# A change to a kernel

A Trainium2 kernel in raw Bass. Each change is traced through the code before it is run; then its result is given, and at the end why.

## The inputs

From the reference program:

~~~python
kernel_name = 'mk_vit_tower_d4_tok_img1024_r4_341d21'
~~~

The reference program's inputs, by name, type and shape:

~~~text
x: float32 [16, 3, 96, 96]
L0_tok_ln1_w: float32 [768]
L0_tok_ln1_b: float32 [768]
L0_tok_lin_w: float32 [768, 256]
L0_tok_lin_b: float32 [256]
L0_tok_ln2_w: float32 [256]
L0_tok_ln2_b: float32 [256]
L0_tok_pos_embedding: float32 [1, 37, 256]
L0_tok_cls_token: float32 [1, 1, 256]
L0_attn_qkv_w: float32 [768, 256]
L0_attn_qkv_b: float32 [768]
L0_attn_proj_w: float32 [256, 256]
L0_attn_proj_b: float32 [256]
L0_attn_rel_pos_emb: float32 [511, 256]
L0_ffn_Ws: float32 [256, 8]
L0_ffn_bs: float32 [8]
L0_ffn_Wg: float32 [8, 256, 688]
L0_ffn_Wu: float32 [8, 256, 688]
L0_ffn_Wd: float32 [8, 688, 256]
L1_attn_Wq: float32 [256, 256]
L1_attn_Wk: float32 [256, 256]
L1_attn_Wv: float32 [256, 256]
L1_attn_Wo: float32 [256, 256]
L1_attn_lq1: float32 [8]
L1_attn_lk1: float32 [8]
L1_attn_lq2: float32 [8]
L1_attn_lk2: float32 [8]
L1_attn_rms_w: float32 [16]
L1_ffn_gate_w: float32 [16, 256]
L1_ffn_expert_bias: float32 [16]
L1_ffn_w1: float32 [16, 256, 256]
L1_ffn_w2: float32 [16, 256, 256]
L1_ffn_w3: float32 [16, 256, 256]
L1_ffn_sw1: float32 [256, 256]
L1_ffn_sw2: float32 [256, 256]
L1_ffn_sw3: float32 [256, 256]
L2_attn_Wq: float32 [256, 1024]
L2_attn_Wk: float32 [256, 1024]
L2_attn_Wv: float32 [256, 1024]
L2_attn_Wo: float32 [1024, 256]
L2_attn_null_k: float32 [1, 16, 1, 64]
L2_attn_null_v: float32 [1, 16, 1, 64]
L2_attn_logit_scale: float32 [16]
L2_ffn_router_weight: float32 [64, 256]
L2_ffn_expert_bias: float32 [64]
L2_ffn_w1: float32 [64, 256, 128]
L2_ffn_w2: float32 [64, 128, 256]
L2_ffn_sw1: float32 [512, 256]
L2_ffn_sw2: float32 [256, 512]
L3_attn_Wq: float32 [256, 256]
L3_attn_Wv: float32 [256, 256]
L3_attn_Wo: float32 [256, 256]
L3_attn_Wg: float32 [256, 256]
L3_attn_beta: float32 [16]
L3_attn_ln_gamma: float32 [256]
L3_attn_ln_beta: float32 [256]
L3_ffn_gate_w: float32 [256, 16]
L3_ffn_gate_b: float32 [16]
L3_ffn_w1: float32 [16, 256, 352]
L3_ffn_b1: float32 [16, 352]
L3_ffn_w3: float32 [16, 256, 352]
L3_ffn_b3: float32 [16, 352]
L3_ffn_w2: float32 [16, 352, 256]
L3_ffn_b2: float32 [16, 256]
L3_ffn_sw1: float32 [256, 704]
L3_ffn_sb1: float32 [704]
L3_ffn_sw3: float32 [256, 704]
L3_ffn_sb3: float32 [704]
L3_ffn_sw2: float32 [704, 256]
L3_ffn_sb2: float32 [256]
~~~

## The kernel

This version passes the check below. Parts that the changes do not touch are left out, as marked.

~~~python
from contextlib import ExitStack
import numpy as np
import concourse.bass as bass
from concourse import mybir
ALU = mybir.AluOpType
ACT = mybir.ActivationFunctionType
AX = mybir.AxisListType
F32 = mybir.dt.float32
F32R = mybir.dt.float32r
BF16 = mybir.dt.bfloat16
P = 128
B, T, D = 16, 37, 256
N = B * T
HN = N // 2
NPAD = 640
TT = NPAD // P
PB = B * (T - 1)
HP = PB // 2
PD = 768
PK = PD // P
KD = D // P
H = 16
OFFSETS = 2 * T - 1
EPS = 1e-5
BANK = 512
MASKED = -1.0e30
SENTINEL = -3.0e38
TAKEN = -2.0e38
LAMBDA_INIT = 0.8 - 0.6 * float(np.exp(-0.3 * 12))
RING = 4
CAPACITY = 2 * ((512 * 6 + 63) // 64)
# ... lines 32 to 34 left out
        self.chunks = H * dv // P
# ... lines 36 to 43 left out
        self.at = sum(len(a.steps) for a in before)
        self.groups_at = sum(a.groups for a in before)
ATT = []
for dv_, keys_, subs_ in ((16, T, 1), (16, T, 2), (64, T + 1, 1)):
    ATT.append(AttentionPlan(dv_, keys_, subs_, list(ATT)))
class ExpertPlan:
    def __init__(self, e, k, f, shared, glu, bias, before):
# ... lines 51 to 56 left out
        self.chunks = self.whole + self.tails
# ... lines 58 to 60 left out
        self.peeled = peeled
        self.segments = [(0, peeled, False)]
        for start, end, final in ((peeled, self.whole, not self.tails), (self.whole, self.chunks, True)):
            looped = max(0, end - start - (1 if final else 0)) // RING * RING
            if looped:
                self.segments.append((start, looped, True))
            if end - start - looped > 0:
                self.segments.append((start + looped, end - start - looped, False))
        self.ungated = [-(-max(0, self.shared_chunks - s) // RING) for s in range(RING)]
        self.up_cols = (4 if glu else 2) * P
# ... lines 71 to 73 left out
        self.at = sum(2 * m.chunks for m in before)
# ... lines 75 to 78 left out
MOE = []
for fields_ in ((8, 2, 688, 0, True, False), (16, 4, 256, 256, True, False),
                (64, 6, 128, 512, False, False), (16, 2, 352, 704, True, True)):
    MOE.append(ExpertPlan(*fields_, list(MOE)))
E_ALL = sum(m.e for m in MOE)
W_MAX = max(m.width for m in MOE)
class NormPlan:
    def __init__(self, n, src, out, after, cols=N, kc=KD, ones="mean_d", w=None, b=None):
        self.n, self.src, self.out, self.after, self.cols = n, src, out, after, cols
        self.kc, self.ones, self.w, self.b = kc, ones, w, b
        self.hc = cols // 2
        self.tiles = [(t, min(P, cols - t * P)) for t in range(TT)]
        self.pieces = [(0, 0, self.hc, 7, 0), (1, self.hc, 3 * P - self.hc, 7, self.hc),
                       (1, 3 * P, cols - 3 * P, 6, P)]
def packed(fields):
    at, out = 0, {}
    for name, width in fields:
        out[name] = (at, width)
        at += width
    return out, at
CONSTS, CONSTS_W = packed([
    ("ident", P), ("mean_d", P), ("mean_pd", P), ("eps", 8), ("head16", 8), ("head64", 2), ("sub", 2), ("shift", 104),
    ("stack37", H), ("stack38", H), ("causal37", T), ("causal38", T + 1)])
VECS, VECS_W = packed([
# ... lines 103 to 105 left out
    ("sb2", 2), ("router_b", E_ALL)])
WEIGHTS_LO, WEIGHTS_LO_W = packed([("lin", PK * D), ("qkv0", KD * 3 * D), ("o0", KD * D),
                                   ("qkv1", KD * 3 * D), ("o1", KD * D)])
WEIGHTS_2, WEIGHTS_2_W = packed([("qkv2", KD * 3 * 1024), ("o2", 8 * D)])
WEIGHTS_3, WEIGHTS_3_W = packed([("qkv3", KD * 3 * D), ("o3", KD * D)])
def vit_tower(nc, ins, out, last_stage=99):
    ctx = ExitStack()
    with ctx:
        sems = {}
        def sem(name):
            if name not in sems:
                sems[name] = ctx.enter_context(nc.semaphore(name))
            return sems[name]
        def sb(name, shape):
            return ctx.enter_context(nc.sbuf_tensor(name, shape, F32))
        def over(name, shape, at):
            return nc.alloc_sbuf_tensor_at(name, shape, F32R, offset=arena_at + at)
        def spread(ap, axis, n):
            ap = ap.unsqueeze(axis)
            shape = list(ap.shape)
            shape[axis] = n
            return ap.broadcast_to(shape)
        ps = ctx.enter_context(nc.psum_tensor("ps", [P, 8, BANK], F32))
        consts = sb("consts", [P, CONSTS_W])
        vecs = sb("vecs", [P, VECS_W])
        weights = sb("weights", [P, max(WEIGHTS_LO_W, WEIGHTS_2_W, WEIGHTS_3_W)])
        router_w = sb("router_w", [P, KD, E_ALL])
        b2 = sb("b2", [H, D])
        h = sb("h", [P, KD, N])
        xn = sb("xn", [P, KD, NPAD])
        arena_at = nc.sbuf_base
        arena = sb("arena", [P, 8 * 2 * B * (T + 1)])
        x_hi, x_lo = (over(n, [P, KD, N], 4 * KD * N * i) for i, n in enumerate(("x_hi", "x_lo")))
        split = {}
        for glu, slots, cols in ((True, 2, 6 * P), (False, 4, 4 * P)):
            split[glu] = [over(f"{n}{slots}", [P, slots, HN], 4 * (2 * KD * N + slots * HN * i))
                          for i, n in enumerate(("hid_hi", "hid_lo"))]
            split[glu] += [over(f"{n}{slots}", [P, RING, cols], 4 * (2 * KD * N + 2 * slots * HN + RING * cols * i))
                           for i, n in enumerate(("w_hi", "w_lo"))]
        q_raw = sb("q_raw", [P, 8 * NPAD])
        v_raw = sb("v_raw", [P, 8 * B * (T + 1)])
        k_ring = sb("k_ring", [P, 2, B * (T + 1)])
        v_stack = sb("v_stack", [P, 4, H * 65])
        scores = sb("scores", [P, 2, H * (T + 1)])
        probs = sb("probs", [P, 2, H * 64])
        row_max = sb("row_max", [P, 2, H])
        probs_t = sb("probs_t", [P, 8 * 2 * T + 27])
        sums_r = sb("sums_r", [P, 2, H])
        att_out = sb("att_out", [P, H * 64])
        att_tmp = sb("att_tmp", [P, H * 16])
        bias0 = sb("bias0", [P, H, T])
        small = sb("small", [P, 96])
        std = sb("std", [P, TT])
        rstd = sb("rstd", [P, TT])
        rms = sb("rms", [P, B // 4 * H])
        act_scratch = sb("act_scratch", [P, 1])
        w_ring = sb("w_ring", [P, RING, W_MAX])
        g_ring = sb("g_ring", [P, RING, N])
        g_tail = sb("g_tail", [P, N])
        router = {n: sb(f"r_{n}", [P, TT, 72]) for n in ("raw", "logit", "hit", "gate")}
        top8 = sb("top8", [P, TT, 8])
        r_small = sb("r_small", [P, 3, TT])
        gates_t = sb("gates_t", [P, NPAD])
        chosen_t = sb("chosen_t", [P, NPAD])
        def const(name):
            at, w = CONSTS[name]
            return consts[:, at:at + w]
        def vec(name, i=0, n=1):
            at = VECS[name][0] + i
            return vecs[:, at:at + n]
        def region(fields, name, k):
            at, w = fields[name]
            return weights[:, at:at + w].rearrange("p (k n) -> p k n", k=k)
        att_w = {0: (region(WEIGHTS_LO, "qkv0", KD), region(WEIGHTS_LO, "o0", KD)),
                 1: (region(WEIGHTS_LO, "qkv1", KD), region(WEIGHTS_LO, "o1", KD)),
                 2: (region(WEIGHTS_2, "qkv2", KD), region(WEIGHTS_2, "o2", 8)),
# ... lines 182 to 201 left out
        def v_view(a):
            return v_raw[:, 0:a.chunks * B * a.keys].rearrange("p (m b s) -> p m b s", m=a.chunks, b=B)
        def k_view(a, slot):
            return k_ring[:, slot, 0:B * a.keys].rearrange("p (b s) -> p b s", b=B)
        def kblk_view(a):
            return arena[:, 0:H * B * a.keys].rearrange("p (m j b s) -> p m j b s", m=a.chunks, j=a.hpc, b=B)
        v_raw_free = v_raw[:, 2 * B * (T + 1):]
        def stack_view(a, slot):
            return v_stack[:, slot, 0:H * (a.dv + 1)].rearrange("p (h d) -> p h d", h=H)
        def stack_parts(a, p, r, odd):
            S, slot = a.keys, 2 * (p % 2)
            rows = slice(64 * odd, 64 * odd + S)
            if a.chunks == 2:
                src = ps[0:S, 4, :].rearrange("p (i h e d) -> p i h e d", i=2, e=2, d=a.dv)[:, :, :, odd, :]
                dst = v_stack[:, slot:slot + 2, 0:H * (a.dv + 1)].rearrange("p i (h e d) -> p i h e d", e=2, d=a.dv + 1)
                return src, dst[rows, :, :, odd, 0:a.dv]
            img, half = divmod(r, 2)
            src = ps[0:S, 4, :].rearrange("p (h e d) -> p h e d", e=2, d=a.dv)[:, :, odd, :]
            dst = stack_view(a, slot + img).rearrange("p (h e) d -> p h e d", e=2)
            return src, dst[rows, 4 * half:4 * half + 4, odd, 0:a.dv]
        def out_view(l, p):
            if l == 1:
                return g_ring[:, :, :].rearrange("p r n -> p (r n)")[:, p * D:(p + 1) * D]
            return att_out[:, 0:ATT[l].chunks * P]
        out_bank = {0: 7, 1: 6, 2: 2}
        def value_banks(l, s):
            return 5 + s % 2 if l == 0 else 5
        def stack_mask(a):
            return const("stack37" if a.keys == T else "stack38")
        gate_rows = {l: nc.dram_tensor(f"gate_rows{l}", [m.whole + H, N], F32, kind="Internal").ap()
                     for l, m in enumerate(MOE)}
        def chunk_walk(eng, m, body):
            for first, count, looped in m.segments:
                if looped:
                    with eng.Fori(0, count // RING) as i:
                        for j in range(RING):
                            body(i * RING + (first + j), first + j, i)
                else:
                    for c in range(first, first + count):
                        body(c, c, 0)
        norms = [NormPlan("patch", patches, None, ("patches_in1", 16), PB, PK, "mean_pd"),
                 NormPlan("embed", embed, None, ("embed_done", 4), PB)]
        for l in range(4):
            norms.append(NormPlan(f"att{l}", h, xn, ("h_embed", 1) if l == 0 else (f"h_moe{l - 1}", 4)))
            if l == 3:
                norms.append(NormPlan("ema", mixed, normed3, ("mixed", 1), w="gamma", b="ln_beta"))
            norms.append(NormPlan(f"moe{l}", h, xn, (f"h_att{l}", 4)))
        for at, s in enumerate(norms):
# ... lines 250 to 256 left out
        def _(sp):
# ... lines 258 to 268 left out
            for l, m in enumerate(MOE):
# ... lines 270 to 272 left out
                def load_weights(c, place, i):
                    slot = place % RING
                    sp.dma_start(w_ring[:, slot, 0:m.width], w_in[c]).then_inc(sem(f"w_in{slot}"), 16)
                def load_gate(c, place, i):
                    if place < m.whole:
                        slot = place % RING
                        row = gate_rows[l][bass.ds(c, 1), :].broadcast_to([P, N])
                        sp.dma_start(g_ring[:, slot, :], row).then_inc(sem(f"gate_in{slot}"), 16)
# ... lines 281 to 284 left out
                def load_next(c, place, i):
                    sp.wait_ge(sem("down_done"), m.at + i * (2 * RING) + 2 * (place - RING) + 2)
                    load_weights(c, place, i)
# ... lines 288 to 296 left out
                def stream(c, place, i):
                    if place >= max(RING, m.shared_chunks):
                        load_next(c, place, i)
                        load_gate(c, place, i)
                    if m.tails and place == m.peeled - 1:
                        for e in range(m.e):
                            r = m.tail_rows
                            row = gate_rows[l][m.shared_chunks + e:m.shared_chunks + e + 1, :].broadcast_to([r, N])
                            sp.dma_start(g_tail[e * r:(e + 1) * r, :], row).then_inc(sem(f"tail_in{l}"), 16)
# ... lines 306 to 316 left out
        def _(pe):
            def keep_busy(bank, n):
                busy = consts[:, 0:2 * P].bitcast(BF16)
                for _ in range(n):
                    pe.matmul(ps[:, bank, 0:BANK], busy[:, 0:P], busy, start=True, stop=True)
            def norm(s, filler=True):
                means(s)
                if filler:
                    keep_busy(3, 6)
                variances(s, filler)
            def means(s):
                for t in range(2):
                    pe.wait_ge(sem(s.after[0]), s.after[1] if s.src is not h else max(1, s.after[1] * (t + 1) // 2))
                    for k in range(s.kc):
                        mm = pe.matmul(ps[:, 4 + t, 0:s.hc], const(s.ones), s.src[:, k, t * s.hc:(t + 1) * s.hc],
                                       start=(k == 0), stop=(k == s.kc - 1))
                    mm.then_inc(sem("mean"), 1)
            def variances(s, filler=False):
                for t, rows in s.tiles:
                    if t in (0, 2):
# ... lines 337 to 344 left out
                for t, rows in s.tiles:
                    bank, col = (7, t * P) if t < 3 else (6, (t - 2) * P)
                    mm = pe.matmul(ps[:, bank, col:col + rows], rstd[0:rows, t:t + 1].broadcast_to([rows, P]),
                                   ident[0:rows, 0:rows], start=True, stop=True)
                    if t in (2, TT - 1):
                        mm.then_inc(sem("rstd_spread"), 1)
            def project(l, w, chunks):
                pe.wait_ge(sem(f"att_w{0 if l == 1 else l}"), 16)
                pe.wait_ge(sem(f"normed_att{l}"), 2)
                j = 0
                for m in range(3 * chunks):
                    for t in range(2):
                        if j >= 8:
                            pe.wait_ge(sem(f"proj_out{l}_{j % 2}"), (j - 8) // 2 + 1)
                        for k in range(KD):
                            mm = pe.matmul(ps[:, j % 8, 0:HN], w[:, k, m * P:(m + 1) * P],
                                           xn[:, k, t * HN:(t + 1) * HN], start=(k == 0), stop=(k == KD - 1))
                        mm.then_inc(sem(f"proj{l}"), 1)
                        j += 1
            def attention(l):
                a = ATT[l]
                w_qkv, w_o = att_w[l]
                project(l, w_qkv, a.chunks)
                kb, vv, S = kblk_view(a), v_view(a), a.keys
                pe.wait_ge(sem("q_pad"), l + 1)
                for par in range(2):
                    pe.wait_ge(sem(f"proj_out{l}_{par}"), 3 * a.chunks)
                keep_busy(2, 10 if l < 2 else 1)
                pe.wait_ge(sem(f"kblk_chunk_v{l}"), a.chunks)
                pe.wait_ge(sem(f"kblk_chunk_s{l}"), a.chunks)
                def score(s):
                    p, i = a.steps[s]
# ... lines 377 to 388 left out
                def stack(p, r):
                    if p * a.rounds + r >= 1:
                        pe.wait_ge(sem(f"stacked_even{l}"), p * a.rounds + r)
                        pe.wait_ge(sem(f"stacked_odd{l}"), p * a.rounds + r)
                    for n in range(4):
                        img, m = divmod(4 * r + n, a.chunks)
                        mm = pe.transpose(ps[0:S, 4, n * P:(n + 1) * P], vv[:, m, 2 * p + img, :], ident)
                    mm.then_inc(sem(f"stack{l}"), 1)
                def turn_out(g):
                    if l == 1:
                        pe.wait_ge(sem("rms_normed"), g + 1)
                    else:
                        pe.wait_ge(sem("summed"), a.at + g + 1)
                    if g:
                        pe.wait_ge(sem("out_copied"), a.groups_at + g)
                    for n in range(a.group):
                        for m in range(a.chunks):
                            dst = ps[:, out_bank[l] + n // 2 + m // 4, (2 * n % 4 + m % 4) * P:(2 * n % 4 + m % 4 + 1) * P]
                            mm = pe.transpose(dst, out_view(l, g * a.group + n)[:, m * P:(m + 1) * P], ident)
                    mm.then_inc(sem("turned"), 1)
                def turn_probs(s):
                    p, i = a.steps[s]
                    pe.wait_ge(sem("exped"), a.at + s + 1)
                    if s >= 1:
                        pe.wait_ge(sem("probs_copied"), a.at + s)
                    if l == 2 and s >= 2:
                        pe.wait_ge(sem("out_copied"), a.groups_at + s - 1)
                    for g in range(8):
                        mm = pe.transpose(ps[:, 2 + g // 4, (g % 4) * P:(g % 4 + 1) * P],
                                          probs[:, s % 2, g * P:(g + 1) * P], ident)
                    mm.then_inc(sem("probs_turned"), 1)
# ... lines 420 to 470 left out
            def output(l, w_o, chunks, src, after):
                pe.wait_ge(sem(after[0]), after[1])
                for t in range(2):
                    for m in range(KD):
                        for k in range(chunks):
                            mm = pe.matmul(ps[:, 4 + 2 * m + t, 0:HN], w_o[:, k, m * P:(m + 1) * P],
                                           src[:, k, t * HN:(t + 1) * HN], start=(k == 0), stop=(k == chunks - 1))
                        mm.then_inc(sem("out_proj"), 1)
            def route(l):
                m = MOE[l]
                pe.wait_ge(sem(f"normed_moe{l}"), 2)
                if l == 0:
                    pe.wait_ge(sem("router_w_in"), 32)
                for t in range(TT):
                    for k in range(KD):
                        mm = pe.matmul(ps[:, 0, t * m.e:(t + 1) * m.e], xn[:, k, t * P:(t + 1) * P],
                                       router_w[:, k, m.col:m.col + m.e], start=(k == 0), stop=(k == KD - 1))
                mm.then_inc(sem("logits"), 1)
            def turn_gates(l):
                m = MOE[l]
                pe.wait_ge(sem("gated"), l + 1)
                for n, src in enumerate([router["gate"], router["hit"]][:2 if l == 2 else 1]):
                    for t in range(TT):
                        mm = pe.transpose(ps[0:m.e, 2 * n + t // 4, (t % 4) * P:(t % 4 + 1) * P],
                                          src[:, t, 0:m.e], ident)
                mm.then_inc(sem("gates_turned"), 1)
# ... lines 497 to 500 left out
                def bank_of(place, t):
                    return 4 + 2 * t if m.glu else 4 + 2 * (place % 2) + t
                def split_product(dst, w_at, slot, xh, xl, first, last, **kw):
                    wh, wl = w_hi[:, slot, w_at:w_at + P], w_lo[:, slot, w_at:w_at + P]
                    pe.matmul(dst, wh, xh, start=first, stop=False, **kw)
                    pe.matmul(dst, wh, xl, start=False, stop=False, **kw)
                    return pe.matmul(dst, wl, xh, start=False, stop=last, **kw)
# ... lines 508 to 526 left out
                def down(place, i, t):
                    slot = place % RING
                    hid = (2 * place + t) % m.slots
                    if 2 * place + t == 0:
                        pe.wait_ge(sem("gates_ready"), l + 1)
                    pe.wait_ge(sem("hid_lo_done"), m.at + i * (2 * RING) + 2 * place + t + 1)
                    for d in range(KD):
                        mm = split_product(ps[:, 2 * d + t, 0:HN], m.up_cols + d * P, slot, hid_hi[:, hid, :],
                                           hid_lo[:, hid, :], place == 0,
                                           2 * place + t >= total - 2 and not m.bias, skip_group_check=True)
                    mm.then_inc(sem("down_done"), 1)
                def down_of(place, t, i):
                    u = 2 * place + t - m.lag
                    if u >= 0:
                        down(u // 2, i, u % 2)
                def body(c, place, i):
                    for t in range(2):
                        up(place, i, t)
                        if 2 * place + t == m.lag - 1:
                            turn_gates(l)
                        down_of(place, t, i)
# ... lines 548 to 592 left out
            for l in range(4):
# ... lines 594 to 598 left out
                else:
                    project(3, att_w[3][0], KD)
                    norm(norm_of["ema"], filler=False)
                    output(3, att_w[3][1], KD, mixed, ("ema_gated", 1))
                if last_stage < 2 * l + 2:
                    break
# ... lines 605 to 608 left out
        def _(act):
            loaded = [0]
            def load_table(func):
                if loaded[0]:
                    act.wait_ge(sem("table_loaded"), loaded[0])
                loaded[0] += 1
                act.activation(act_scratch[:, :], ident[:, 0:1], func).then_inc(sem("table_loaded"), 1)
            def norm(s, after=None):
                load_table(ACT.Sqrt)
                squares(s)
                deviations(s)
                if after is not None:
                    load_table(after)
            def squares(s):
                for t in range(2):
                    act.wait_ge(sem("centred"), s.at + t + 1)
                    cols = slice(t * s.hc, (t + 1) * s.hc)
                    act.activation(s.sq[:, :, cols], s.cen[:, :, cols], ACT.Square).then_inc(sem("square"), 1)
            def deviations(s):
                act.wait_ge(sem("var"), s.index + 1)
                rows = s.tiles[-1][1]
                act.activation(std[:, 0:TT - 1], ps[:, 6, 0:TT - 1], ACT.Sqrt, bias=eps_col)
                act.activation(std[0:rows, TT - 1:TT], ps[0:rows, 6, TT - 1:TT], ACT.Sqrt,
                               bias=eps_col[0:rows]).then_inc(sem("std"), 1)
            def from_proj(l, j):
                act.wait_ge(sem(f"proj{l}"), j + 1)
            def attention(l):
                a = ATT[l]
                S = a.keys
                if l == 0:
                    act.wait_ge(sem("q_bias_scaled"), 1)
                for j in range(0, 6 * a.chunks, 2):
                    kind, m = divmod(j // 2, a.chunks)
                    from_proj(l, j)
                    src = ps[:, j % 8, 0:HN]
                    imgs = src.rearrange("p (b s) -> p b s", b=B // 2)
                    done = sem(f"proj_out{l}_0")
                    if kind == 0 and l == 0:
                        act.activation(q_all[:, m, 0:HN], src, ACT.Identity, bias=small[:, m:m + 1],
                                       scale=0.25).then_inc(done, 1)
                    elif kind == 0 and l == 1:
                        if m == 0:
                            act.wait_ge(sem("sub_scaled"), 1)
                        act.activation(q_all[:, m, 0:HN], src, ACT.Identity, scale=small[:, 8:9])
                        act.activation(q_all[:, 2 + m, 0:HN], src, ACT.Identity, scale=small[:, 9:10]).then_inc(done, 1)
                    elif kind == 0:
                        if m == 0:
                            act.wait_ge(sem("logit_scale_ready"), 1)
                        act.activation(q_all[:, m, 0:HN], src, ACT.Identity, scale=small[:, 24 + m:25 + m]).then_inc(done, 1)
                    elif kind == 1:
                        if m >= 2:
                            act.wait_ge(sem(f"kblk_chunk_v{l}"), m - 1)
                            act.wait_ge(sem(f"kblk_chunk_s{l}"), m - 1)
                        bias = vec("k_b", m) if l == 0 else 0.0
                        act.activation(k_view(a, m % 2)[:, 0:B // 2, 0:T], imgs, ACT.Identity, bias=bias).then_inc(done, 1)
                    else:
                        bias = vec("v_b", m) if l == 0 else 0.0
                        act.activation(v_view(a)[:, m, 0:B // 2, 0:T], imgs, ACT.Identity, bias=bias).then_inc(done, 1)
                    if kind == 1:
                        act.wait_ge(sem(f"k_chunk{l}"), m + 1)
                        act.wait_ge(sem(f"proj_out{l}_0"), a.chunks + m + 1)
                        hm = const("head16" if a.dv == 16 else "head64")
                        heads = range(1, a.hpc, 3)
                        for jh in heads:
                            ins_ = act.activation(kblk_view(a)[:, m, jh], k_view(a, m % 2), ACT.Copy, scale=hm[:, jh:jh + 1])
                        ins_.then_inc(sem(f"kblk_chunk_s{l}"), 1)
                def stack_even(p, rounds):
                    for r in rounds:
                        act.wait_ge(sem(f"stack{l}"), p * a.rounds + r + 1)
                        if p >= 2:
                            act.wait_ge(sem("valued"), a.at + (p - 1) * a.subs)
                        src, dst = stack_parts(a, p, r, 0)
                        act.activation(dst, src, ACT.Copy).then_inc(sem(f"stacked_even{l}"), 1)
                def exponentials(s):
                    act.wait_ge(sem("shifted"), a.at + s + 1)
                    if s >= 2:
                        act.wait_ge(sem("probs_turned"), a.at + s - 1)
                    act.activation(probs[:, s % 2, :].rearrange("p (h k) -> p h k", h=H)[:, :, 0:S],
                                   scores[:, s % 2, 0:H * S].rearrange("p (h s) -> p h s", h=H),
                                   ACT.Exp).then_inc(sem("exped"), 1)
                act.wait_ge(sem("stack_ones"), l + 1)
                stack_even(0, range(a.rounds))
                exponentials(0)
                for s, (p, i) in enumerate(a.steps):
                    stacks = s + 1 < len(a.steps) and a.steps[s + 1][1] == 0
                    if s + 1 < len(a.steps):
                        exponentials(s + 1)
# ... lines 696 to 701 left out
                    src = ps[:, 2:4, :].rearrange("p b (g i t) -> p (b g) i t", g=4, i=2)
                    act.activation(pt, src[:, :, :, 0:T], ACT.Copy).then_inc(sem("probs_copied"), 1)
                    if l == 1 and s - 1 in a.turn_at:
                        root_mean_square(a.turn_at.index(s - 1))
                    if stacks:
# ... lines 707 to 715 left out
            def root_mean_square(g):
                act.wait_ge(sem("mean_square"), g + 1)
                act.activation(rms[:, :], rms[:, :], ACT.Sqrt).then_inc(sem("rms_ready"), 1)
            def copy_out(l, a, g):
                act.wait_ge(sem("turned"), a.groups_at + g + 1)
                for n in range(a.group):
                    p = g * a.group + n
                    bank = out_bank[l] + n // 2
                    src = ps[:, bank:bank + a.chunks // 4 + 1, :].rearrange("p b (m i t) -> p (b m) i t", m=4, i=2)
                    at = 2 * n % 4
                    src = src[:, at:at + a.chunks, :, 0:T]
                    dst = q_all[:, 0:a.chunks, 2 * p * T:2 * (p + 1) * T].rearrange("p m (i t) -> p m i t", i=2)
                    ins_ = act.activation(dst, src, ACT.Copy, scale=small[:, 10:11] if l == 1 else 1.0)
                ins_.then_inc(sem("out_copied"), 1)
            def route(l):
                m = MOE[l]
                if l == 2:
                    act.wait_ge(sem("logits"), l + 1)
                    src = ps[:, 0, 0:TT * m.e].rearrange("p (t e) -> p t e", t=TT)
                    act.activation(router["raw"][:, :, 0:m.e], src, ACT.Sigmoid).then_inc(sem("sigmoid2"), 1)
                else:
                    act.wait_ge(sem(f"raw_shifted{l}"), 1)
                    act.activation(router["gate"][:, :, 0:m.e], router["gate"][:, :, 0:m.e], ACT.Exp).then_inc(sem(f"raw_exp{l}"), 1)
            def split_weights(l, place, i):
                m = MOE[l]
                w_hi = split[m.glu][2]
                slot = place % RING
                act.wait_ge(sem(f"w_in{slot}"), i * 16 + 16 * (place // RING + 1 + m.weights_at[slot]))
                if place >= RING:
                    act.wait_ge(sem("down_done"), m.at + i * (2 * RING) + 2 * (place - RING) + 2)
                act.activation(w_hi[:, slot, 0:m.split_cols], w_ring[:, slot, 0:m.split_cols],
                               ACT.Copy).then_inc(sem("w_hi_done"), 1)
            def experts(l):
                m = MOE[l]
                func = ACT.Silu if m.glu else ACT.Gelu_apprx_tanh
                hid_hi = split[m.glu][0]
                def high_part(i, u):
                    unit = m.at + i * (2 * RING) + u
                    act.wait_ge(sem("hidden_done"), unit + 1)
                    if u >= m.slots:
                        act.wait_ge(sem("down_done"), unit - m.slots + 1)
                    act.activation(hid_hi[:, u % m.slots, :], hidden[:, u % 2, :], ACT.Copy).then_inc(sem("hid_hi_done"), 1)
                def body(c, place, i):
                    for t in range(2):
# ... lines 760 to 783 left out
            for n, (t, at, width, bank, col) in enumerate(s.pieces):
                act.wait_ge(sem("rstd_spread"), t + 1)
                act.activation(rstd_rows[:, at:at + width], ps[:, bank, col:col + width], ACT.Copy).then_inc(sem("rstd_out"), 1)
            for n in range(2 * KD):
                t, m = divmod(n, KD)
# ... lines 789 to 797 left out
            for l in range(4):
# ... lines 799 to 803 left out
                else:
                    for j in range(0, 12, 2):
# ... lines 806 to 808 left out
                        act.activation(dst[:, m, 0:HN], ps[:, j % 8, 0:HN],
                                       ACT.Silu if kind == 2 else ACT.Copy).then_inc(sem("proj_out3_0"), 1)
                    for m in range(KD):
                        j = 9 + 2 * m
# ... lines 813 to 818 left out
                for t in range(2):
                    cols = slice(t * HN, (t + 1) * HN)
                    act.wait_ge(sem(f"normed_moe{l}"), t + 1)
                    act.activation(x_hi[:, :, cols], xn[:, :, cols], ACT.Copy).then_inc(sem("x_hi_done"), 1)
                split_weights(l, 0, 0)
                route(l)
# ... lines 825 to 827 left out
        def _(pool):
            pool.memset(xn[:, :, N:NPAD], 0.0).then_inc(sem("xn_pad"), 1)
            pool.memset(probs_t[:, :], 1.0).then_inc(sem("probs_t_pad"), 1)
            pool.memset(att_out[:, :], 0.0).then_inc(sem("att_out_pad"), 1)
            for l in range(4):
# ... lines 833 to 840 left out
                for s in range(len(a.steps) if a else 0):
                    S = a.keys
                    pool.wait_ge(sem("maxed"), a.at + s + 1)
                    sc = scores[:, s % 2, 0:H * S].rearrange("p (h s) -> p h s", h=H)
                    pool.tensor_tensor(sc, sc, spread(row_max[:, s % 2, :], 2, S), ALU.subtract).then_inc(sem("shifted"), 1)
        @block.vector
        def _(dve):
            chain = [0]
            def link(ins_):
                chain[0] += 1
                ins_.then_inc(sem("vector_chain"), 1)
                dve.wait_ge(sem("vector_chain"), chain[0])
            def centre(s):
                dve.wait_ge(sem(s.after[0]), s.after[1])
                for t in range(2):
                    cols = slice(t * s.hc, (t + 1) * s.hc)
                    dve.wait_ge(sem("mean"), s.at + t + 1)
                    dve.tensor_tensor(s.cen[:, :, cols], s.src[:, :, cols], spread(ps[:, 4 + t, 0:s.hc], 1, s.kc),
                                      ALU.subtract).then_inc(sem("centred"), 1)
            def reciprocals(s):
                rows = s.tiles[-1][1]
                dve.wait_ge(sem("std"), s.index + 1)
                dve.reciprocal(rstd[:, 0:TT - 1], std[:, 0:TT - 1])
                dve.reciprocal(rstd[0:rows, TT - 1:TT], std[0:rows, TT - 1:TT]).then_inc(sem("rstd_ready"), 1)
            def norm(s, done):
# ... lines 866 to 868 left out
                for t, at, width, bank, col in s.pieces:
                    cols = slice(at, at + width)
                    dve.wait_ge(sem("rstd_spread"), s.at + t + 1)
                    ins_ = dve.tensor_tensor(s.out[:, :, cols], s.cen[:, :, cols],
                                             spread(ps[:, bank, col:col + width], 1, s.kc), ALU.mult)
                    if s.w:
                        link(ins_)
                        for k in range(s.kc):
                            ins_ = dve.tensor_scalar(s.out[:, k, cols], s.out[:, k, cols], vec(s.w, k), vec(s.b, k),
                                                     ALU.mult, ALU.add)
                    if at != s.hc:
                        ins_.then_inc(sem(done), 1)
            def attention(l):
                a = ATT[l]
                S = a.keys
                dve.wait_ge(sem(f"normed_att{l}"), 2)
                dve.memset(q_all[:, 0:a.subs * a.chunks, N:NPAD], 0.0).then_inc(sem("q_pad"), 1)
                dve.wait_ge(sem("att_zeroed"), 2 * l + 2)
                ones = v_stack[:, :, 0:H * (a.dv + 1)].rearrange("p i (h d) -> p i h d", h=H)[:, :, :, a.dv]
                dve.tensor_copy(ones, spread(stack_mask(a), 1, 4)).then_inc(sem("stack_ones"), 1)
                if l == 2:
                    for slot in range(2):
                        link(dve.memset(k_ring[:, slot, :], 0.0))
                    for m in range(a.chunks):
                        link(dve.tensor_copy(v_view(a)[:, m, :, T:S], spread(vec("null_v", m), 1, B)))
                    link(dve.tensor_scalar(small[:, 24:32], small[:, 32:40], 0.125, None, ALU.mult))
                    dve.tensor_copy(small[:, 92:93], small[:, 24:25]).then_inc(sem("logit_scale_ready"), 1)
                for j in range(1, 6 * a.chunks, 2):
                    kind, m = divmod(j // 2, a.chunks)
                    dve.wait_ge(sem(f"proj{l}"), j + 1)
                    src = ps[:, j % 8, 0:HN]
                    imgs = src.rearrange("p (b s) -> p b s", b=B // 2)
                    done = sem(f"proj_out{l}_1")
                    if kind == 0 and l == 0:
                        dve.tensor_scalar(q_all[:, m, HN:N], src, vec("q_b", m), 0.25, ALU.add, ALU.mult).then_inc(done, 1)
                    elif kind == 0 and l == 1:
                        for i in range(2):
                            ins_ = dve.tensor_scalar(q_all[:, 2 * i + m, HN:N], src, small[:, 8 + i:9 + i], None, ALU.mult)
                        ins_.then_inc(done, 1)
                    elif kind == 0:
                        dve.tensor_scalar(q_all[:, m, HN:N], src, small[:, 24 + m:25 + m], None, ALU.mult).then_inc(done, 1)
                    elif kind == 1:
                        if m >= 2:
                            dve.wait_ge(sem(f"kblk_chunk_v{l}"), m - 1)
                            dve.wait_ge(sem(f"kblk_chunk_s{l}"), m - 1)
# ... lines 914 to 924 left out
                        for jh in range(a.hpc):
                            if jh % 3 != 1:
                                ins_ = dve.tensor_scalar(kblk_view(a)[:, m, jh], k_view(a, m % 2), hm[:, jh:jh + 1], None, ALU.mult)
                                if first:
                                    ins_.then_inc(sem(f"k_chunk{l}"), 1)
                                    first = False
                                    last_ins = None
                                else:
                                    last_ins = ins_
                        if last_ins is not None:
                            last_ins.then_inc(sem(f"kblk_chunk_v{l}"), 1)
                        else:
# ... lines 937 to 958 left out
                def stack_odd(p, rounds):
                    for r in rounds:
                        dve.wait_ge(sem(f"stacked_even{l}"), p * a.rounds + r + 1)
                        if p >= 2:
                            dve.wait_ge(sem("valued"), a.at + (p - 1) * a.subs)
                        src, dst = stack_parts(a, p, r, 1)
                        dve.tensor_copy(dst, src).then_inc(sem(f"stacked_odd{l}"), 1)
                def summed(s):
                    p, i = a.steps[s]
                    d1 = a.dv + 1
                    dve.wait_ge(sem("valued"), a.at + s + 1)
                    if l != 1 and s >= 1:
                        dve.wait_ge(sem("turned"), a.groups_at + s)
                    if l == 2:
                        parts = [(ps[:, 5 + b, 0:n * d1].rearrange("p (h d) -> p h d", h=n), 6 * b, n)
                                 for b, n in enumerate((6, 6, 4))]
                    else:
                        parts = [(ps[:, value_banks(l, s), 0:H * d1].rearrange("p (h d) -> p h d", h=H), 0, H)]
# ... lines 977 to 990 left out
                def group_view(g):
                    return g_ring[:, :, :].rearrange("p r n -> p (r n)")[:, g * a.group * D:(g + 1) * a.group * D]
                def mean_square(g):
                    o = group_view(g)
                    sq = v_raw_free[:, 0:a.group * D]
                    link(dve.tensor_tensor(sq, o, o, ALU.mult))
                    link(dve.tensor_reduce(rms[:, :], sq.rearrange("p (h d) -> p h d", d=a.dv), AX.X, ALU.add))
                    dve.tensor_scalar(rms[:, :], rms[:, :], 1.0 / a.dv, EPS, ALU.mult, ALU.add).then_inc(sem("mean_square"), 1)
                def rms_norm(g):
                    o = group_view(g).rearrange("p (h d) -> p h d", d=a.dv)
                    dve.wait_ge(sem("rms_ready"), g + 1)
                    link(dve.reciprocal(rms[:, :], rms[:, :]))
                    dve.tensor_tensor(o, o, spread(rms[:, :], 2, a.dv), ALU.mult).then_inc(sem("rms_normed"), 1)
# ... lines 1004 to 1022 left out
            def residual(l, bias):
                for t in range(2):
                    for m in range(KD):
                        cols = slice(t * HN, (t + 1) * HN)
                        dve.wait_ge(sem("out_proj"), 4 * l + 2 * t + m + 1)
                        src = ps[:, 4 + 2 * m + t, 0:HN]
                        if bias:
                            ins_ = dve.scalar_tensor_tensor(h[:, m, cols], src, vec(bias, m), h[:, m, cols], ALU.add, ALU.add)
                        else:
                            ins_ = dve.tensor_tensor(h[:, m, cols], src, h[:, m, cols], ALU.add)
                        ins_.then_inc(sem(f"h_att{l}"), 1)
# ... lines 1034 to 1053 left out
            def route(l):
                m = MOE[l]
                E, K = m.e, m.k
# ... lines 1057 to 1072 left out
                else:
                    link(dve.tensor_tensor(raw[:, :, 0:E], src, bias, ALU.add))
                    link(dve.tensor_reduce(r_small[:, 0, :], raw[:, :, 0:E], AX.X, ALU.max))
                    dve.tensor_tensor(gate[:, :, 0:E], raw[:, :, 0:E], spread(r_small[:, 0, :], 2, E),
                                      ALU.subtract).then_inc(sem("raw_shifted3"), 1)
                    dve.wait_ge(sem("raw_exp3"), 1)
                    link(dve.tensor_reduce(r_small[:, 1, :], gate[:, :, 0:E], AX.X, ALU.add))
# ... lines 1080 to 1091 left out
                if l in (0, 1):
# ... lines 1093 to 1095 left out
                    dve.tensor_tensor(gate[:, :, 0:E], gate[:, :, 0:E], spread(r_small[:, 0, :], 2, E),
                                      ALU.subtract).then_inc(sem(f"raw_shifted{l}"), 1)
                    dve.wait_ge(sem(f"raw_exp{l}"), 1)
                elif l == 2:
# ... lines 1100 to 1109 left out
            def spread_gates(l):
                E = MOE[l].e
                dve.wait_ge(sem("gates_turned"), l + 1)
                turned = lambda first: ps[0:E, first:first + 2, :].rearrange("p b n -> p (b n)")[:, 0:NPAD]
                if l != 2:
                    dve.tensor_copy(gates_t[0:E, 0:NPAD], turned(0)).then_inc(sem("gates_ready"), 1)
                else:
                    link(dve.tensor_copy(chosen_t[0:E, 0:NPAD], turned(2)))
                    link(dve.tensor_tensor_scan(g_tail[0:E, 0:N], chosen_t[0:E, 0:N], gates_t[0:E, 0:N], 0.0, ALU.add, ALU.add))
                    dve.scalar_tensor_tensor(gates_t[0:E, 0:N], g_tail[0:E, 0:N], float(CAPACITY), turned(0)[:, 0:N],
                                             ALU.is_le, ALU.mult).then_inc(sem("gates_ready"), 1)
            def split_weights(l, place, i):
                m = MOE[l]
                w_hi, w_lo = split[m.glu][2:]
                slot = place % RING
                dve.wait_ge(sem("w_hi_done"), m.chunks_at + i * RING + place + 1)
                dve.tensor_tensor(w_lo[:, slot, 0:m.split_cols], w_ring[:, slot, 0:m.split_cols],
                                  w_hi[:, slot, 0:m.split_cols].bitcast(F32), ALU.subtract).then_inc(sem("w_lo_done"), 1)
            def experts(l):
                m = MOE[l]
                hid_hi, hid_lo = split[m.glu][:2]
                def low_part(i, u):
                    dve.wait_ge(sem("hid_hi_done"), m.at + i * (2 * RING) + u + 1)
                    dve.tensor_tensor(hid_lo[:, u % m.slots, :], hidden[:, u % 2, :], hid_hi[:, u % m.slots, :].bitcast(F32),
                                      ALU.subtract).then_inc(sem("hid_lo_done"), 1)
                def body(c, place, i):
                    slot = place % RING
# ... lines 1137 to 1260 left out
            for l in range(4):
# ... lines 1262 to 1272 left out
                for t in range(2):
                    cols = slice(t * HN, (t + 1) * HN)
                    dve.wait_ge(sem("x_hi_done"), 2 * l + t + 1)
                    dve.tensor_tensor(x_lo[:, :, cols], xn[:, :, cols], x_hi[:, :, cols].bitcast(F32),
                                      ALU.subtract).then_inc(sem("x_split"), 1)
                split_weights(l, 0, 0)
                route(l)
                experts(l)
def lay_out(x):
    f = {k: np.asarray(v) for k, v in x.items()}
    def cols(v):
        return v.reshape(-1, P).T
    def rows(w):
        return w.reshape(-1, P, w.shape[1]).transpose(1, 0, 2).reshape(P, -1)
# ... lines 1287 to 1291 left out
    def put(arr, fields, name, val):
        at, w = fields[name]
        arr[:, at:at + w] = np.asarray(val).reshape(-1, w)
# ... lines 1295 to 1319 left out
    put(v, VECS, "lambdas", np.tile(lam, (P, 1)))
    put(v, VECS, "rms_w", np.tile(f["L1_attn_rms_w"], 8)[:, None])
# ... lines 1322 to 1326 left out
    put(v, VECS, "router_b", np.tile(np.concatenate(biases), (P, 1)))
# ... lines 1328 to 1352 left out
    def pack(l, ups, down, biases=()):
        m = MOE[l]
        cols_ = []
        for routed, shared in ups:
            r = chunk_rows(m, routed, shared)
            cols_.append(r.reshape(-1, P, KD, P).transpose(0, 3, 2, 1).reshape(-1, P, KD * P))
        cols_.append(chunk_rows(m, *down))
        for routed, shared in biases:
            cols_.append(chunk_rows(m, routed[:, :, None], None if shared is None else shared[:, None]))
        return np.concatenate(cols_, 2)
# ... lines 1363 to 1371 left out
def kernel(**inputs):
    import concourse.bacc as _bacc
    from concourse.bass_utils import run_bass_kernel_spmd as _run
    nc = _bacc.Bacc("TRN2", target_bir_lowering=False, num_devices=1)
    arrays = {f"in_{k}": a for k, a in lay_out(inputs).items()}
    ins = {k[3:]: nc.dram_tensor(k, a.shape, mybir.dt.from_np(a.dtype), kind="ExternalInput").ap()
           for k, a in arrays.items()}
    out = nc.dram_tensor("out_tokens", (P, KD, N), F32, kind="ExternalOutput").ap()
    vit_tower(nc, ins, out)
    r = _run(nc, [arrays], core_ids=[0])
    got = r.results[0]["out_tokens"]
    return np.ascontiguousarray(got.transpose(2, 1, 0).reshape(B, T, D))
~~~

## The check

Each version is built for the chip and then run in the instruction-level simulator with its race detector on. The run must end, and the outputs must be finite and agree with the reference within bounds. A version can fail by a data race, a semaphore race, a deadlock, NaN or inf, wrong values, a read of memory that it has not written, or a refusal by the build. The simulator fills memory that was never written with NaN and refuses most reads of bytes that still belong to an earlier tile.

## Change 1, to the kernel above

~~~diff
--- before.py
+++ after.py
@@ -118,8 +118,8 @@
             return sems[name]
         def sb(name, shape):
             return ctx.enter_context(nc.sbuf_tensor(name, shape, F32))
-        def over(name, shape, at):
-            return nc.alloc_sbuf_tensor_at(name, shape, F32R, offset=arena_at + at)
+        def over(name, shape, at, base=None):
+            return nc.alloc_sbuf_tensor_at(name, shape, F32R, offset=(arena_at if base is None else base) + at)
         def spread(ap, axis, n):
             ap = ap.unsqueeze(axis)
             shape = list(ap.shape)
@@ -146,6 +146,7 @@
         v_raw = sb("v_raw", [P, 8 * B * (T + 1)])
         k_ring = sb("k_ring", [P, 2, B * (T + 1)])
         v_stack = sb("v_stack", [P, 4, H * 65])
+        scores_at = nc.sbuf_base
         scores = sb("scores", [P, 2, H * (T + 1)])
         probs = sb("probs", [P, 2, H * 64])
         row_max = sb("row_max", [P, 2, H])
@@ -160,7 +161,11 @@
         rms = sb("rms", [P, B // 4 * H])
         act_scratch = sb("act_scratch", [P, 1])
         w_ring = sb("w_ring", [P, RING, W_MAX])
+        g_ring_at = nc.sbuf_base
         g_ring = sb("g_ring", [P, RING, N])
+        x2_hi, x2_lo = (over(n, [P, KD, N], 4 * KD * N * i, g_ring_at) for i, n in enumerate(("x2_hi", "x2_lo")))
+        w2_hi, w2_lo = (over(n, [P, 2, KD * P], 4 * 2 * KD * P * i, scores_at)
+                        for i, n in enumerate(("w2_hi", "w2_lo")))
         g_tail = sb("g_tail", [P, N])
         router = {n: sb(f"r_{n}", [P, TT, 72]) for n in ("raw", "logit", "hit", "gate")}
         top8 = sb("top8", [P, TT, 8])
@@ -357,8 +362,19 @@
                         if j >= 8:
                             pe.wait_ge(sem(f"proj_out{l}_{j % 2}"), (j - 8) // 2 + 1)
                         for k in range(KD):
+                            cols = slice(t * HN, (t + 1) * HN)
+                            if l == 2:
+                                if t == k == 0:
+                                    pe.wait_ge(sem("w2_lo_done"), m + 1)
+                                if m == k == 0:
+                                    pe.wait_ge(sem("x2_lo_done"), t + 1)
+                                wh, wl = (a_[:, m % 2, k * P:(k + 1) * P] for a_ in (w2_hi, w2_lo))
+                                pe.matmul(ps[:, j % 8, 0:HN], wh, x2_hi[:, k, cols], start=(k == 0), stop=False)
+                                pe.matmul(ps[:, j % 8, 0:HN], wh, x2_lo[:, k, cols], start=False, stop=False)
+                                mm = pe.matmul(ps[:, j % 8, 0:HN], wl, x2_hi[:, k, cols], start=False, stop=(k == KD - 1))
+                                continue
                             mm = pe.matmul(ps[:, j % 8, 0:HN], w[:, k, m * P:(m + 1) * P],
-                                           xn[:, k, t * HN:(t + 1) * HN], start=(k == 0), stop=(k == KD - 1))
+                                           xn[:, k, cols], start=(k == 0), stop=(k == KD - 1))
                         mm.then_inc(sem(f"proj{l}"), 1)
                         j += 1
             def attention(l):
@@ -637,8 +653,24 @@
                 S = a.keys
                 if l == 0:
                     act.wait_ge(sem("q_bias_scaled"), 1)
+                def high_weights(m):
+                    if m == 0:
+                        act.wait_ge(sem("att_w2"), 16)
+                    if m >= 2:
+                        act.wait_ge(sem("proj2"), 2 * (m - 1))
+                    act.activation(w2_hi[:, m % 2, :].rearrange("p (k n) -> p k n", k=KD),
+                                   att_w[2][0][:, :, m * P:(m + 1) * P], ACT.Copy).then_inc(sem("w2_hi_done"), 1)
+                if l == 2:
+                    high_weights(0)
+                    high_weights(1)
+                    for t in range(2):
+                        cols = slice(t * HN, (t + 1) * HN)
+                        act.wait_ge(sem("normed_att2"), t + 1)
+                        act.activation(x2_hi[:, :, cols], xn[:, :, cols], ACT.Copy).then_inc(sem("x2_hi_done"), 1)
                 for j in range(0, 6 * a.chunks, 2):
                     kind, m = divmod(j // 2, a.chunks)
+                    if l == 2 and 1 <= j // 2 < 3 * a.chunks - 1:
+                        high_weights(j // 2 + 1)
                     from_proj(l, j)
                     src = ps[:, j % 8, 0:HN]
                     imgs = src.rearrange("p (b s) -> p b s", b=B // 2)
@@ -881,6 +913,20 @@
             def attention(l):
                 a = ATT[l]
                 S = a.keys
+                def low_weights(m):
+                    dve.wait_ge(sem("w2_hi_done"), m + 1)
+                    dve.tensor_tensor(w2_lo[:, m % 2, :].rearrange("p (k n) -> p k n", k=KD),
+                                      att_w[2][0][:, :, m * P:(m + 1) * P],
+                                      w2_hi[:, m % 2, :].bitcast(F32).rearrange("p (k n) -> p k n", k=KD),
+                                      ALU.subtract).then_inc(sem("w2_lo_done"), 1)
+                if l == 2:
+                    low_weights(0)
+                    for t in range(2):
+                        cols = slice(t * HN, (t + 1) * HN)
+                        dve.wait_ge(sem("x2_hi_done"), t + 1)
+                        dve.tensor_tensor(x2_lo[:, :, cols], xn[:, :, cols], x2_hi[:, :, cols].bitcast(F32),
+                                          ALU.subtract).then_inc(sem("x2_lo_done"), 1)
+                    low_weights(1)
                 dve.wait_ge(sem(f"normed_att{l}"), 2)
                 dve.memset(q_all[:, 0:a.subs * a.chunks, N:NPAD], 0.0).then_inc(sem("q_pad"), 1)
                 dve.wait_ge(sem("att_zeroed"), 2 * l + 2)
@@ -895,6 +941,8 @@
                     dve.tensor_copy(small[:, 92:93], small[:, 24:25]).then_inc(sem("logit_scale_ready"), 1)
                 for j in range(1, 6 * a.chunks, 2):
                     kind, m = divmod(j // 2, a.chunks)
+                    if l == 2 and 1 <= j // 2 < 3 * a.chunks - 1:
+                        low_weights(j // 2 + 1)
                     dve.wait_ge(sem(f"proj{l}"), j + 1)
                     src = ps[:, j % 8, 0:HN]
                     imgs = src.rearrange("p (b s) -> p b s", b=B // 2)
~~~

### Trace

1. Diff by hunk.
- `over` gains `base`; without it the offset is unchanged.
- `scores_at` records the base before `scores`; `g_ring_at` the base before `g_ring`. `x2_hi`/`x2_lo` are laid over `g_ring`, `w2_hi`/`w2_lo` over `scores`, all F32R.
- PE `project`: for l == 2, three F32R products per k replace one F32 product. New waits are on `w2_lo_done` and `x2_lo_done`.
- ACT `attention`: `high_weights(m)` and the `x2_hi` copies. Semaphores `w2_hi_done`, `x2_hi_done`; waits on `att_w2`, `proj2`, `normed_att2`.
- DVE `attention`: `low_weights(m)` and `x2_lo`. Semaphores `w2_lo_done`, `x2_lo_done`.

2. Do the overlays fit? `scores` is 2·16·38 = 1216 floats = 4864 B. `w2_hi` is 2·256 floats = 2048 B and `w2_lo` starts at 2048 and ends at 4096 B, below 4864, so `probs` is not reached. `g_ring` is 4·592 = 2368 floats = 9472 B; each x2 half is 2·592·4 = 4736 B, ending at 9472 exactly. If the allocator rounded the base up before placing `g_ring`, the overlay would begin in the gap and end earlier than `g_ring`, so `g_tail` stays clear in that case too.

3. Could `alloc_sbuf_tensor_at` move the allocation base, putting `g_tail` on top of `probs`? The arena overlays test this: the last ends at 2368 + 2368 + 4096 = 8832 floats, against the arena's 9728. Had the base moved to 8832, `q_raw` would share bytes with the block keys of the working version, which use H·B·38 = 9728 floats. The base is evidently not pulled back. No growth in space follows.

4. Are the new operands legal? PE reads F32R stationary [128,128] and F32R moving [128,296], writing 296 fp32 columns of one bank: under 512. Writers are ACT Copy to F32R and a DVE subtract to F32R from F32 and a `bitcast(F32)` view; both are in SBUF over 128 partitions. Each `w2_hi[:, m % 2, :]` is 256 floats, viewed as k=2, n=128; the source slice `att_w[2][0][:, :, m*P:(m+1)*P]` is [128,2,128]. Shapes match, and k order matches `k * P:(k + 1) * P`.

5. Does accumulation hold? For each j: k=0 issues start=True, then False, False; k=1 issues three with start=False, the last with stop=True. The Trainium skill's PSUM page says `first_mm` clears the bank's bits once and later matmuls add; only one group is open per bank j % 8. `continue` leaves `mm` bound to the last product, and `mm.then_inc(sem("proj2"), 1)` lies outside the k loop. Each j still increments once, 48 in all for chunks = 16·64/128 = 8.

6. Are the weight slots recycled safely? `high_weights(2)` writes slot 0, last read at m=0, j=0,1; it waits `proj2 >= 2*(2-1) = 2`. m=3: waits 4, covering j=2,3. m=13: waits 24, covering j=22,23 (m=11). m=23: waits 44, covering m=21. DVE writes `w2_lo` for m after `w2_hi_done >= m+1`, which follows that same `proj2` wait for m ≥ 2. DVE's read of `w2_hi` for m−2 precedes `w2_lo_done` m−1, which PE awaits before those products. Every reuse is closed through PE.

7. Can the three engines lock? Before the loops ACT produces hi 0 and 1 and DVE lo 0 and 1. At ACT trip n=1, `high_weights(2)` needs proj2 = 2, served by lo 0. DVE trip 1 needs `w2_hi_done` 3, then `proj2 >= 4`, served by lo 1. PE m=2 needs `w2_lo_done` 3, given by DVE trip 1 before its proj wait. At n=10, ACT needs 20 (m=9, lo 9 from trip 8), DVE needs hi 11 from ACT trip 10, which ACT issues before its own evacuation. At n=22 index 23 is made; n=23 makes none. Total 24 on both sides, equal to 3·8.

8. Do kind 1 trips add a cycle? At n=8..15 ACT waits `k_chunk2 >= m + 1` after its evacuation. DVE delivers it after `low_weights(n+1)`, whose hi was already issued in the same ACT trip, and after proj 2n+2, whose weights came at trip n−1. PE bank reuse for j ≥ 8 waits for evacuations three or more trips back, compatible with this order. No cycle.

9. Does the preamble block? ACT waits `att_w2`, the load PE already needed; then `normed_att2` 1 and 2. DVE has issued its norm before entering `attention`, so those arrive. DVE waits hi 1 and `x2_hi_done`; ACT waits directly on nothing from DVE attention until `logit_scale_ready` in its loop. Clean.

10. Is `xn` ready per half? The first piece writes 0:296 and increments to 1; the piece at 296 has no increment, and the last, 384:592, raises 2. ACT reads 0:296 at 1 and 296:592 at 2. The DVE page calls that queue strict FIFO, and PE's retained wait of 2 relies on the same order. DVE's own read in `x2_lo` follows `x2_hi_done`, hence the norm's increments. PE waits `x2_lo_done` t+1 at m = k = 0 for each t.

11. Who holds the weights when ACT and DVE read them? ACT waits `att_w2` 16. DVE has no such wait, but `w2_hi_done` follows ACT's. The later load for layer 3 is left out; a load ordered after PE's layer 2 output is also after these reads, since PE consumed `w2_lo_done` 24.

12. Is `scores` free? Its layer 1 users finish through `exped`, PE, the experts and `var` before ACT enters attention(2). Its next write is DVE's `scored`, after DVE waited `proj2` 48 and after score products; PE completes matmuls in order. Partly left out, though nothing printed opens it.

13. Is `g_ring` free? Layer 1's outputs and gates end before `h_moe1` and the norm. `out_view(2, p)` is `att_out`, and `mean_square` uses the ring only for layer 1. Layer 2 has 512/128 = 4 shared chunks; `stream` loads a gate only at place ≥ 4, after `down_done` inside layer 2's experts. The lines placing `cen`, `sq` and `hidden` are left out; no verdict rests on them.

14. Values: hi·hi + hi·lo + lo·hi drops only lo·lo, as `split_product` does. Error stays near fp32 level, so routing should not move materially.

15. Forecast: a pass. The riskiest access is the ACT rewrite of a `w2_hi` slot while PE may still read it, closed by `act.wait_ge(sem("proj2"), 2 * (m - 1))`. What remains is an alias in the omitted view definitions.

Verdict before the run: it passes the check (chance of passing: 86 in 100).

### Result

The version passed the check.

## Why change 1 passed

A near version deadlocked:

~~~text
DeadlockException: Deadlock detected!
simulate(): machine quiescent with 40 timeline(s) still parked — deadlock:
  core 0 I-270: parked on SemWait { wait: SyncWait { sync_type: semaphore, id: 112, ant_name: Some("gates_ready"), wait_mode: sem_ge_imm, wait_value: Some(3), wait_reg: None }, receive_overhead_ns: 0 }
  core 0 I-3145: parked on SemWait { wait: SyncWait { sync_type: semaphore, id: 190, ant_name: Some("w2_lo_done"), wait_mode: sem_ge_imm, wait_value: Some(10), wait_reg: None }, receive_overhead_ns: 29 }
[cut]
~~~

From that version to this one:

~~~diff
--- before.py
+++ after.py
@@ -670,4 +670,6 @@
                 for j in range(0, 6 * a.chunks, 2):
                     kind, m = divmod(j // 2, a.chunks)
+                    if l == 2 and 1 <= j // 2 < 3 * a.chunks - 1:
+                        high_weights(j // 2 + 1)
                     from_proj(l, j)
                     src = ps[:, j % 8, 0:HN]
@@ -703,6 +705,4 @@
                             ins_ = act.activation(kblk_view(a)[:, m, jh], k_view(a, m % 2), ACT.Copy, scale=hm[:, jh:jh + 1])
                         ins_.then_inc(sem(f"kblk_chunk_s{l}"), 1)
-                    if l == 2 and 1 <= j // 2 < 3 * a.chunks - 1:
-                        high_weights(j // 2 + 1)
                 def stack_even(p, rounds):
                     for r in rounds:
~~~

The place most easily broken is where `high_weights` stands in ACT's loop. In this version it runs before `from_proj` and before the kind 1 wait `act.wait_ge(sem(f"k_chunk{l}"), m + 1)`.

At trip j // 2 = 8 (kind 1, m = 0), DVE first runs `low_weights(9)`, which waits `w2_hi_done` >= 10. Only afterwards does it reach the key products that raise `k_chunk2`. ACT has already issued `high_weights(9)`, which needs `proj2` >= 16, the products of index 7. Their weights were split at trip 6. So DVE passes, PE gets `w2_lo_done` 10, and ACT's later wait for `k_chunk2` >= 1 is met.

The near version put the call after the kind 1 block. ACT then waits for `k_chunk2` >= 1, DVE waits for `w2_hi_done` >= 10, and neither can move. Trips 0 to 7 are kind 0 and skip that wait, so the first stall is at trip 8. The message's I-3145, parked on `w2_lo_done` with value 10, fits PE at m = 9, whose wait is `m + 1`. The parked `gates_ready` wait for 3 is likely downstream, since layer 2 never reaches its gates. The ACT and DVE waits are not in the visible part of the message and are derived from the code. The rule comes from the code: each engine's waits block what it issues later.

On a chip. No chip run of this version is shown, and a pass in the simulator leaves that open.

The trace in hindsight. The forecast was right. Step 8 decided it, with step 7: it says `low_weights(n+1)` has its "hi was already issued in the same ACT trip", and that is exactly the order the near version lacks. No step's reasoning is found false, but step 10 misattributes a source: the words "strict FIFO" for the Vector queue stand on the PSUM and TensorE pages of the Trainium skill, while its DVE state page says only that the queue is in order. Step 15 named slot reuse as the riskiest access, while the near run shows the placement before the `k_chunk2` wait was the closer danger; steps 7 and 8 had closed it. Steps 11, 12 and 13 rested partly on left-out lines: the layer 3 weight load, `scored`, and the definitions of `cen`, `sq` and `hidden`. Step 3 inferred allocator behaviour from the older overlays. The pass settles these overlay doubts for the simulated run, and the closeness of the split products for the tested inputs.

To carry over. When a producer step is added to a loop in which two engines already wait on each other, check on the first trip of each kind that the producer stands before its engine's wait on the consumer; here the first kind 1 trip decides.
